# A change to a kernel

A Trainium2 kernel in Tile for eight cores. Each change is traced through the code before it is run; then its result is given, and at the end why.

## The inputs

From the reference program:

~~~python
kernel_name = 'mk_seq_postln_d1_jaxref_r8_5652fb'
~~~

The reference program's inputs, by name, type and shape, before any split over the cores:

~~~text
L0_attn_x: bfloat16 [4, 1024, 128]
L0_attn_Wq: bfloat16 [128, 128]
L0_attn_Wk: bfloat16 [128, 128]
L0_attn_Wv: bfloat16 [128, 128]
L0_attn_Wo: bfloat16 [128, 128]
L0_attn_W_down_kv: bfloat16 [128, 32]
L0_attn_W_up_k: bfloat16 [32, 128]
L0_attn_W_up_v: bfloat16 [32, 128]
L0_ffn_w_router: bfloat16 [128, 8]
L0_ffn_fc1_w: bfloat16 [8, 128, 256]
L0_ffn_fc2_w: bfloat16 [8, 128, 128]
L0_ffn_gate_w: bfloat16 [128, 256]
L0_ffn_up_w: bfloat16 [128, 256]
L0_ffn_down_w: bfloat16 [256, 128]
~~~

## The kernel

This version passes the check below.

~~~python
import numpy as np
from concourse import bass, mybir
FP = mybir.dt.float32
FR = mybir.dt.float32r
BF = mybir.dt.bfloat16
HF = mybir.dt.float16
ET = mybir.EngineType
U32 = mybir.dt.uint32
ACT = mybir.ActivationFunctionType
ALU = mybir.AluOpType
S = 1024
D = 128
NH = 16
HD = 8
OWN = 512
NB = 4
C = 0.01 * 0.01
SCALE = float(1.0 / (np.sqrt(np.float32(D)) + 1e-8))
EPS = 1e-5
SHIFT = 12.0
TINY = 1e-9
def input_shard_spec():
    return {"L0_attn_x": (("core_a", "core_b"), None, None)}
def _consts():
    c = np.zeros((2, 128, 4), np.float32)
    for h, sgn in ((0, -1.0), (1, 1.0)):
        c[h, :, 0] = sgn * C
        c[h, :, 1] = -512.0 * C
        c[h, :, 2] = sgn * 512.0
    m = np.zeros((128, 72), np.float32)
    p = np.arange(128)
    for j in range(8):
        m[:, j] = (p // 8) % 8 == j
    m[:, 16] = -0.5
    for h in range(16):
        m[:, 20 + h] = p // 8 == h
    for j in range(4):
        for e in range(9):
            m[32 * j + e, 36 + 9 * j + e] = 1.0
    m[:, 8:16] = np.arange(8)[None, :]
    return c, m
def kernel(tc, ins, outs):
    nc = tc.nc
    x = ins["L0_attn_x"]
    out = outs[0]
    groups = [list(range(8))]
    c_np, m_np = _consts()
    cst_d = nc.inline_tensor(c_np, "own_consts")
    msk_d = nc.inline_tensor(m_np, "own_masks")
    with (
        tc.sbuf_pool(name="w", bufs=1) as w,
        tc.sbuf_pool(name="work", bufs=2) as wk,
        tc.psum_pool(name="ps_s", bufs=2) as ps_s,
        tc.psum_pool(name="ps_o", bufs=1) as ps_o,
        tc.psum_pool(name="ps_m", bufs=3) as ps_m,
    ):
        def mtile(dtype=FP):
            return ps_m.tile([128, 1024 if dtype in (BF, HF) else 512], dtype, name="m", tag="m")
        def stile():
            return ps_s.tile([128, 2, 512], FP, name="sc", tag="sc")
        xa = w.tile([128, 2, NB, D], BF, name="xa")
        xo = w.tile([128, NB, D], BF, name="xo")
        cst = w.tile([128, 4], FP, name="cst")
        msk = w.tile([128, 72], FP, name="msk")
        wq = w.tile([128, D], BF, name="wq")
        wkk = w.tile([128, D], BF, name="wkk")
        wv = w.tile([128, D], BF, name="wv")
        wo = w.tile([128, D], BF, name="wo")
        wd = w.tile([128, 32], BF, name="wd")
        wu = w.tile([32, 2, D], BF, name="wu")
        wr = w.tile([128, 8], BF, name="wr")
        fc1 = w.tile([128, 8, 256], BF, name="fc1")
        fc2 = w.tile([128, 8, 128], BF, name="fc2")
        gw = w.tile([128, 2, 256], BF, name="gw")
        dw = w.tile([128, 2, 128], BF, name="dw")
        half_g = nc.gpsimd.partition_id() % 2
        half_p = nc.tensor.partition_id() % 2
        with tc.manual_schedule(engines={ET.SP}):
            nc.sync.dma_start(out=xa[:], in_=x[0].rearrange("(h p i) d -> p h i d", h=2, i=4))
            nc.sync.dma_start(out=wq[:], in_=ins["L0_attn_Wq"][:, :])
            nc.sync.dma_start(out=wd[:], in_=ins["L0_attn_W_down_kv"][:, :])
            nc.sync.dma_start(out=wu[:, 0, :], in_=ins["L0_attn_W_up_k"][:, :])
            nc.sync.dma_start(out=wu[:, 1, :], in_=ins["L0_attn_W_up_v"][:, :])
            half = nc.sync.partition_id() % 2
            nc.sync.dma_start(out=cst[:], in_=cst_d[bass.ds(half, 1), :, :].rearrange("o p c -> (o p) c"))
            nc.sync.dma_start(out=wo[:], in_=ins["L0_attn_Wo"][:, :])
            nc.sync.dma_start(out=xo[:], in_=x[0, bass.ds(half * OWN, OWN), :].rearrange("(i p) d -> p i d", p=128))
            nc.sync.dma_start(out=wr[:], in_=ins["L0_ffn_w_router"][:, :])
            nc.sync.dma_start(out=gw[:, 0, :], in_=ins["L0_ffn_gate_w"][:, :])
            nc.sync.dma_start(out=gw[:, 1, :], in_=ins["L0_ffn_up_w"][:, :])
            nc.sync.dma_start(out=fc1[:], in_=ins["L0_ffn_fc1_w"][:, :, :].rearrange("e d i -> d e i"))
            nc.sync.dma_start(out=dw[:], in_=ins["L0_ffn_down_w"][:, :].rearrange("(k i) d -> i k d", k=2))
            nc.sync.dma_start(out=fc2[:], in_=ins["L0_ffn_fc2_w"][:, :, :].rearrange("e i d -> i e d"))
        iod = w.tile([128, 128], FP, name="iod")
        iot = w.tile([128, 512], FP, name="iot")
        zero = w.tile([128, 512], HF, name="zero")
        vx = w.tile([128, 8, NH, 32], HF, name="vx")
        sel = w.tile([128, 36], FR, name="sel")
        wd_r = w.tile([128, 32], FR, name="wd_r")
        wu_r = w.tile([32, 256], FR, name="wu_r")
        wq_r = w.tile([128, D], FR, name="wq_r")
        wo_r = w.tile([128, D], FR, name="wo_r")
        wr_r = w.tile([128, 8], FR, name="wr_r")
        ident = w.tile([128, 128], BF, name="ident")
        ident_h = w.tile([128, 128], HF, name="ident_h")
        ident_r = w.tile([128, 128], FR, name="ident_r")
        ea = w.tile([128, OWN], FP, name="ea")
        eb = w.tile([128, OWN], FP, name="eb")
        ek = w.tile([128, OWN], FP, name="ek")
        dd = w.tile([128, 128], FP, name="dd")
        jnk = w.tile([128, 1], FP, name="jnk")
        kA = w.tile([128, OWN], FR, name="kA")
        kB = w.tile([128, OWN], FR, name="kB")
        kO = w.tile([128, OWN], FR, name="kO")
        qf = w.tile([128, OWN], FP, name="qf")
        qv = w.tile([128, 2, OWN], FP, name="qv")
        qm = w.tile([128, NB, 3, 8, 128], FR, name="qm")
        wkvT = w.tile([128, 128], FR, name="wkvT")
        wlT = w.tile([32, 128], FR, name="wlT")
        wkvr = w.tile([128, 2, 128], FR, name="wkvr")
        xoT = w.tile([128, OWN], FR, name="xoT")
        xtT = w.tile([128, OWN], FR, name="xtT")
        stg = w.tile([128, 128], FP, name="stg")
        def masks(I, v, gp):
            src = qv[:, v, I * 128:(I + 1) * 128] if v < 2 else qv[:, bass.ds(1 - half_g, 1), I * 128:(I + 1) * 128].rearrange("p o t -> p (o t)")
            nc.gpsimd.tensor_tensor(qm[:, I, v, 4 * gp:4 * gp + 4], src.unsqueeze(1).to_broadcast([128, 4, 128]),
                                    msk[:, 4 * gp:4 * gp + 4].unsqueeze(2).to_broadcast([128, 4, 128]), ALU.mult)
        def qk(dst, I, J, gp, g, n=512):
            ps = slice(64 * g, 64 * g + 64)
            if J >= 4:
                kk, v = kO[ps, (J - 4) * 128:(J - 3) * 128], 2
            elif J <= I:
                kk, v = kA[ps, J * 128:(J + 1) * 128], 0
            else:
                kk, v = kB[ps, J * 128:(J + 1) * 128], 1
            rhs = qm[ps, I, v, 4 * gp:4 * gp + 4, :].rearrange("p j t -> p (j t)")
            nc.tensor.matmul(dst[:, 0:n], lhsT=kk, rhs=rhs[:, 0:n], start=True, stop=True)
        def lntiles():
            return (wk.tile([128, 6], FP, name="st"), wk.tile([128, 2], FP, name="mv"), wk.tile([128, 1], FP, name="rs"))
        def stats(src, st, mv, rs):
            nc.vector.bn_stats(st[:], src)
            nc.vector.bn_aggr(mv[:], st[:])
            nc.vector.tensor_scalar(mv[:, 1:2], mv[:, 1:2], EPS, None, ALU.add)
            nc.gpsimd.tensor_tensor(rs[:], mv[:, 1:2], msk[:, 16:17], ALU.pow)
        def stats_act(src, st, mv, rs):
            nc.vector.bn_stats(st[:], src)
            nc.vector.bn_aggr(mv[:], st[:])
            nc.scalar.activation(mv[:, 1:2], mv[:, 1:2], ACT.Sqrt, bias=eps_t[:])
            nc.vector.reciprocal(rs[:], mv[:, 1:2])
        eps_t = w.tile([128, 1], FP, name="eps_t")
        def send(I, mine):
            every = wk.tile([128, 8, 128], BF, name="every", bufs=4)
            with tc.collective(replica_groups=groups, shared_outs=[every[:]], sems=1) as cc:
                (recv,) = cc.sems
                cc.remote_dma_broadcast_einops(every[:], mine[:], remote_sem=recv, repeat="R p f -> S p R f")
                cc.wait_inc(recv, 16, acquire=[every[:]])
            ov = out[:, :, :].rearrange("b (h i p) d -> i p (b h) d", h=2, i=4)
            nc.sync.dma_start(out=ov[I], in_=every[:])
        slot = [0]
        delayed = {}
        def at_slot(s, fn):
            delayed.setdefault(max(s, slot[0] + 1), []).append(fn)
        rcs = w.tile([128, NB, NH], FP, name="rcs")
        vmx = w.tile([128, 1], FP, name="vmx")
        okc = w.tile([128, 4], FP, name="okc")
        okv = w.tile([128, NB * NH], FP, name="okv")
        okw = w.tile([128, NB * NH], FP, name="okw")
        okb = w.tile([128, 2], BF, name="okb")
        oka = w.tile([128, 8, 2], BF, name="oka")
        oneb = w.tile([128, 1], BF, name="oneb")
        flm = w.tile([1, 1], FP, name="flm")
        fl = w.tile([1, 1], mybir.dt.int32, name="fl")
        def check_v():
            nc.vector.tensor_reduce(vmx[:], vx[:, :, :, 0:HD], mybir.AxisListType.XYZ, ALU.max, apply_absolute_value=True)
            nc.gpsimd.tensor_scalar(okc[:, 0:1], vmx[:], 6e4, None, ALU.is_le)
            nc.gpsimd.tensor_scalar(okc[:, 1:2], vmx[:], 1e-2, None, ALU.is_ge)
            nc.gpsimd.tensor_tensor(okc[:, 0:1], okc[:, 0:1], okc[:, 1:2], ALU.mult)
        def check_den():
            f = rcs[:].rearrange("p i h -> p (i h)")
            nc.gpsimd.tensor_scalar(okv[:], f, 500.0, None, ALU.is_le)
            nc.gpsimd.tensor_scalar(okw[:], f, 1e-9, None, ALU.is_gt)
            nc.gpsimd.tensor_tensor(okv[:], okv[:], okw[:], ALU.mult)
            nc.gpsimd.tensor_tensor(okv[:], okv[:], okc[:, 0:1].to_broadcast([128, NB * NH]), ALU.mult)
            n = NB * NH
            while n > 2:
                n //= 2
                nc.gpsimd.tensor_tensor(okv[:, 0:n] if n > 2 else okb[:], okv[:, 0:n], okv[:, n:2 * n], ALU.mult)
            with tc.collective(replica_groups=groups, shared_outs=[oka[:]], sems=1) as cc:
                (recv,) = cc.sems
                cc.remote_dma_broadcast_einops(oka[:], okb[:], remote_sem=recv, repeat="R p f -> S p R f")
                cc.wait_inc(recv, 16, acquire=[oka[:]])
        def flag_mm(p):
            nc.tensor.matmul(p, lhsT=oneb[:], rhs=oka[:].rearrange("p r f -> p (r f)"), start=True, stop=True)
        def flag_vec(p):
            nc.vector.tensor_reduce(flm[:], p, mybir.AxisListType.X, ALU.min)
            nc.vector.tensor_scalar(fl[:], flm[:], 127.5, None, ALU.is_lt)
        def head(O, I):
            Osb = wk.tile([128, 512], FR, name="Osb")
            if I < NB - 1:
                nc.vector.tensor_scalar(Osb[:], O[:], TINY, None, ALU.add)
            else:
                nc.scalar.activation(Osb[:], O[:], ACT.Copy, bias=TINY)
            return Osb
        def gather(I, Osb):
            pa = mtile()
            for b in range(4):
                nc.tensor.matmul(pa[:, b * 36:(b + 1) * 36], lhsT=Osb[:, b * 128:(b + 1) * 128], rhs=sel[:], start=True, stop=True)
            pv = pa[:, 0:144].rearrange("p (h e) -> p h e", h=NH)
            at = wk.tile([128, NH, HD], FR, name="at")
            rc = rcs[:, I, :]
            nc.vector.reciprocal(rc, pv[:, :, HD])
            nc.vector.tensor_mul(at[:], pv[:, :, 0:HD], rc.unsqueeze(2).to_broadcast([128, NH, HD]))
            return at
        def trans(dst_r, dst_h, src):
            p1 = mtile(FR)
            nc.tensor.transpose(p1[:, 0:128], src, ident_r[:])
            nc.vector.tensor_copy(dst_r[:], p1[:, 0:128])
            if dst_h is not None:
                nc.vector.tensor_copy(dst_h[:], dst_r[:])
        def wo_y(xi, aT, y):
            p2 = mtile()
            nc.tensor.matmul(p2[:, 0:128], lhsT=aT[:], rhs=wo_r[:], start=True, stop=True)
            nc.vector.tensor_add(y[:], p2[:, 0:128], xi)
        class Router:
            def __init__(self, wsc, wdt):
                t = lambda n, f, d=FP: wk.tile([128, f], d, name=n)
                self.lg, self.m8, self.ix = t("lg", 8), t("m8", 8), t("ix", 8, U32)
                self.ixf, self.dlt, self.w1, self.w2 = t("ixf", 2), t("dlt", 1), t("w1", 1), t("w2", 1)
                self.Wa, self.Wb = t("Wa", 8), t("Wb", 8)
                self.W = wk.tile([128, 8], wdt, name="W%d" % (wdt == HF))
                self.wsc = wsc
            def mm(self, x1Tr):
                p4 = mtile()
                nc.tensor.matmul(p4[:, 0:8], lhsT=x1Tr[:], rhs=wr_r[:], start=True, stop=True)
                nc.vector.tensor_copy(self.lg[:], p4[:, 0:8])
                nc.vector.max(self.m8[:], self.lg[:])
                nc.vector.tensor_sub(self.dlt[:], self.m8[:, 0:1], self.m8[:, 1:2])
                nc.vector.max_index(self.ix[:], self.m8[:], self.lg[:])
                nc.vector.tensor_copy(self.ixf[:], self.ix[:, 0:2])
            def tanh(self):
                nc.scalar.activation(self.dlt[:], self.dlt[:], ACT.Tanh, scale=0.5)
            def weights(self):
                s = self.wsc
                nc.vector.tensor_scalar(self.w1[:], self.dlt[:], s, s, ALU.mult, ALU.add)
                nc.vector.tensor_scalar(self.w2[:], self.dlt[:], -s, s, ALU.mult, ALU.add)
                nc.vector.tensor_scalar(self.Wa[:], msk[:, 8:16], self.ixf[:, 0:1], self.w1[:], ALU.is_equal, ALU.mult)
                nc.vector.tensor_scalar(self.Wb[:], msk[:, 8:16], self.ixf[:, 1:2], self.w2[:], ALU.is_equal, ALU.mult)
                nc.vector.tensor_add(self.W[:], self.Wa[:], self.Wb[:])
        def fc1mm(b, k, part, dst, x1T):
            if b < 4:
                l = fc1[:, 2 * b + k, part * 128:(part + 1) * 128]
            else:
                l = gw[:, part, k * 128:(k + 1) * 128]
            nc.tensor.matmul(dst[:, part * 256 + k * 128:part * 256 + (k + 1) * 128], lhsT=l, rhs=x1T[:], start=True, stop=True)
        def post(I, at):
            yield None
            at = gather(I, at)
            yield None
            aT = wk.tile([128, 128], FR, name="aT")
            trans(aT, None, at[:].rearrange("p h d -> p (h d)"))
            yield None
            y = wk.tile([128, 128], FP, name="y")
            wo_y(xo[:, I, :], aT, y)
            st, mv, rs = lntiles()
            stats(y[:], st, mv, rs)
            yield None
            yield None
            x1 = wk.tile([128, 128], FR, name="x1")
            nc.vector.tensor_scalar(x1[:], y[:], mv[:, 0:1], rs[:], ALU.subtract, ALU.mult)
            yield None
            x1Tr = wk.tile([128, 128], FR, name="x1Tr")
            x1T = wk.tile([128, 128], HF, name="x1T")
            trans(x1Tr, x1T, x1[:])
            yield None
            yield None
            R = Router(0.25, FP)
            R.mm(x1Tr)
            aa = wk.tile([128, 5, 256], BF, name="aa")
            acc = wk.tile([128, 128], FP, name="acc")
            acc2 = wk.tile([128, 128], FP, name="acc2")
            yield 110
            def silu(b, ph, first):
                th = wk.tile([128, 256], FP, name="th")
                nc.scalar.activation(th[:], ph[:, 0:256], ACT.Tanh, scale=0.5)
                if first:
                    R.tanh()
                u = wk.tile([128, 256], FP, name="u")
                nc.vector.scalar_tensor_tensor(u[:], th[:], 1.0, ph[:, 0:256], ALU.add, ALU.mult)
                nc.vector.tensor_mul(aa[:, b, :], u[:], ph[:, 256:512])
                if first:
                    R.weights()
            fin = {}
            for i, b in enumerate((4, 0, 1, 2, 3)):
                ph = mtile()
                for k in range(2):
                    for part in range(2):
                        fc1mm(b, k, part, ph, x1T)
                        if not (k == 1 and part == 1):
                            yield 107
                fin[b] = slot[0]
                at_slot(slot[0] + 1, lambda b=b, ph=ph, i=i: silu(b, ph, i == 0))
                yield 107
            for bb in (4, 0, 2):
                while slot[0] < fin[{4: 4, 0: 1, 2: 3}[bb]] + 3:
                    yield None
                py = mtile()
                if bb == 4:
                    for k in range(2):
                        nc.tensor.matmul(py[:, 0:128], lhsT=aa[:, 4, k * 128:(k + 1) * 128], rhs=dw[:, k, :], start=(k == 0), stop=(k == 1))
                    nc.vector.scalar_tensor_tensor(acc[:], py[:, 0:128], 0.5, x1[:], ALU.mult, ALU.add)
                    yield 214
                else:
                    for q in range(4):
                        e = bb * 2 + q
                        nc.tensor.matmul(py[:, q * 128:(q + 1) * 128], lhsT=aa[:, e // 2, (e % 2) * 128:(e % 2) * 128 + 128], rhs=fc2[:, e, :], start=True, stop=True)
                        yield 107
                    for q in range(4):
                        e = bb * 2 + q
                        if e == 0:
                            nc.vector.tensor_scalar(acc2[:], py[:, 0:128], R.W[:, 0:1], None, ALU.mult)
                        else:
                            a = acc2 if e % 2 == 0 else acc
                            nc.vector.scalar_tensor_tensor(a[:], py[:, q * 128:(q + 1) * 128], R.W[:, e:e + 1], a[:], ALU.mult, ALU.add)
            nc.vector.tensor_add(acc[:], acc[:], acc2[:])
            st, mv, rs = lntiles()
            stats(acc[:], st, mv, rs)
            yield None
            yield None
            mine = wk.tile([128, 128], BF, name="mine", bufs=4)
            nc.vector.tensor_scalar(mine[:], acc[:], mv[:, 0:1], rs[:], ALU.subtract, ALU.mult)
            send(I, mine)
        def tail(xi, at, finish, fast):
            nc.scalar.activation(jnk[:], jnk[:], ACT.Sqrt)
            yield
            if fast:
                at = gather(3, at)
                check_den()
            aT = wk.tile([128, 128], FR, name="aT")
            trans(aT, None, at[:].rearrange("p h d -> p (h d)"))
            yield
            y = wk.tile([128, 128], FP, name="y")
            wo_y(xi, aT, y)
            st, mv, rs = lntiles()
            stats_act(y[:], st, mv, rs)
            nc.scalar.activation(jnk[:], jnk[:], ACT.Silu)
            yield
            x1 = wk.tile([128, 128], FR, name="x1")
            nc.vector.tensor_scalar(x1[:], y[:], mv[:, 0:1], rs[:], ALU.subtract, ALU.mult)
            yield
            x1Tr = wk.tile([128, 128], FR, name="x1Tr")
            x1T = wk.tile([128, 128], HF, name="x1T")
            p1 = mtile(FR)
            nc.tensor.transpose(p1[:, 0:128], x1[:], ident_r[:])
            nc.vector.tensor_copy(x1Tr[:], p1[:, 0:128])
            nc.scalar.activation(x1T[:], x1Tr[:], ACT.Copy)
            R = Router(0.5, HF)
            R.mm(x1Tr)
            aa = wk.tile([128, 5, 256], BF, name="aa")
            s1 = stile()
            s2 = stile()
            banks = {4: mtile()[:], 0: mtile()[:], 1: mtile()[:], 2: s1[:, 0, :], 3: s2[:, 0, :]}
            wb = [s1[:, 1, :], s2[:, 1, :]]
            acc = ps_o.tile([128, 512], FP, name="O")
            ths = {}
            order = (4, 0, 1, 2, 3)
            for b in order:
                for k in range(2):
                    for part in range(2):
                        fc1mm(b, k, part, banks[b], x1T)
                th = wk.tile([128, 256], BF, name="tht", bufs=5)
                nc.scalar.activation(th[:], banks[b][:, 0:256], ACT.Silu)
                ths[b] = th
                if b == 4:
                    R.tanh()
            def gate(b):
                nc.vector.tensor_mul(aa[:, b, :] if b == 4 else ths[b][:], ths[b][:], banks[b][:, 256:512])
            nc.scalar.activation(jnk[:], jnk[:], ACT.Sqrt)
            gate(4)
            R.weights()
            for e in range(8):
                nc.tensor.matmul(wb[e // 4][:, (e % 4) * 128:(e % 4 + 1) * 128], lhsT=R.W[:, e:e + 1].to_broadcast([128, 128]), rhs=ident_h[:], start=True, stop=True)
            A = acc[:, 0:128]
            nc.tensor.matmul(A, lhsT=ident_r[:], rhs=x1[:], start=True, stop=False)
            gate(0)
            gate(1)
            for k in range(2):
                nc.tensor.matmul(A, lhsT=aa[:, 4, k * 128:(k + 1) * 128], rhs=dw[:, k, :], start=False, stop=False)
            def fold(b):
                nc.vector.tensor_mul(aa[:, b, :], ths[b][:], wb[b // 2][:, (b % 2) * 256:(b % 2 + 1) * 256])
                for k in range(2):
                    nc.tensor.matmul(A, lhsT=aa[:, b, k * 128:(k + 1) * 128], rhs=fc2[:, 2 * b + k, :], start=False, stop=(b == 3 and k == 1))
            fold(0)
            gate(2)
            fold(1)
            gate(3)
            fold(2)
            fold(3)
            st, mv, rs = lntiles()
            if fast:
                pf = mtile()
                flag_mm(pf[0:1, 0:16])
            stats_act(A, st, mv, rs)
            mine = wk.tile([128, 128], BF, name="mine", bufs=4)
            nc.vector.tensor_scalar(mine[:], A, mv[:, 0:1], rs[:], ALU.subtract, ALU.mult)
            finish(mine)
            if fast:
                flag_vec(pf[0:1, 0:16])
        with tc.manual_schedule(engines={ET.PE, ET.Activation, ET.DVE, ET.Pool}):
            nc.scalar.dma_start(out=wkk[:], in_=ins["L0_attn_Wk"][:, :])
            nc.scalar.dma_start(out=wv[:], in_=ins["L0_attn_Wv"][:, :])
            nc.scalar.dma_start(out=msk[:], in_=msk_d[:, :])
            nc.gpsimd.iota(iod[:], pattern=[[-1, 128]], base=0, channel_multiplier=1, allow_small_or_imprecise_dtypes=True)
            nc.vector.memset(jnk[:], 0.0)
            nc.vector.memset(zero[:], 0.0)
            nc.vector.memset(eps_t[:], EPS)
            nc.vector.memset(oneb[:], 1.0)
            nc.scalar.activation(jnk[:], jnk[:], ACT.Exp)
            nc.gpsimd.iota(iot[:], pattern=[[1, 512]], base=0, channel_multiplier=0, allow_small_or_imprecise_dtypes=True)
            nc.vector.tensor_scalar(ident[:], iod[:], 0.0, None, ALU.is_equal)
            nc.vector.tensor_scalar(stg[:], iod[:], 0.0, None, ALU.max)
            nc.vector.tensor_scalar(ident_r[:], iod[:], 0.0, None, ALU.is_equal)
            nc.vector.tensor_scalar(ident_h[:], iod[:], 0.0, None, ALU.is_equal)
            nc.gpsimd.memset(vx[:, 0:4], 0.0)
            nc.vector.memset(vx[:, 4:8], 0.0)
            nc.gpsimd.memset(vx[:, :, :, HD:HD + 1], 1.0)
            nc.gpsimd.tensor_copy(sel[:], msk[:, 36:72])
            nc.gpsimd.tensor_copy(wq_r[:], wq[:])
            nc.gpsimd.tensor_copy(wd_r[:], wd[:])
            nc.gpsimd.tensor_copy(wu_r[:, 0:128], wu[:, 0, :])
            nc.gpsimd.tensor_copy(wu_r[:, 128:256], wu[:, 1, :])
            ptx = stile()
            ptx2 = stile()
            O0 = ps_o.tile([128, 512], FP, name="O")
            def junk(O, n, start=False):
                nc.tensor.matmul(O[:, 512 - n:512], lhsT=zero[:, 0:128], rhs=zero[:, 0:n], start=start, stop=False, skip_group_check=True)
            def xtrans(p, h):
                for i in range(NB):
                    src = xa[:, bass.ds(h, 1), i, :].rearrange("p o d -> p (o d)")
                    nc.tensor.matmul(p[:, 0, i * 128:(i + 1) * 128], lhsT=src, rhs=ident[:], start=True, stop=True)
            def xevac(dst, p):
                nc.scalar.activation(dst[:].rearrange("p (t i) -> p i t", i=4), p[:, 0, :].rearrange("p (i t) -> p i t", i=4), ACT.Copy)
            junk(O0, 512, True)
            for _ in range(6):
                junk(O0, 368)
            pw = mtile()
            xtrans(ptx, half_p)
            xevac(xoT, ptx)
            nc.tensor.matmul(pw[:, 0:128], lhsT=wkk[:], rhs=ident[:], start=True, stop=False)
            nc.tensor.matmul(pw[:, 0:128], lhsT=wv[:], rhs=ident[:], start=False, stop=True)
            nc.vector.tensor_copy(wkvT[:], pw[:, 0:128])
            xtrans(ptx2, 1 - half_p)
            nc.scalar.activation(eb[:, 0:128], iot[:, 0:128], ACT.Exp, scale=C)
            xevac(xtT, ptx2)
            nc.scalar.activation(ea[:], iot[:], ACT.Exp, scale=-C)
            pw2 = mtile()
            nc.tensor.matmul(pw2[0:32, 0:128], lhsT=wd_r[:], rhs=wkvT[:], start=True, stop=True)
            nc.vector.tensor_copy(wlT[:], pw2[0:32, 0:128])
            pq = mtile()
            nc.tensor.matmul(pq[:], lhsT=wq_r[:], rhs=xoT[:], start=True, stop=True)
            nc.scalar.activation(eb[:, 128:512], iot[:, 128:512], ACT.Exp, scale=C)
            nc.scalar.activation(dd[:], stg[:], ACT.Exp, scale=-2.0 * C)
            pw3 = mtile()
            nc.tensor.matmul(pw3[:, 0:256], lhsT=wlT[:], rhs=wu_r[:], start=True, stop=True)
            def stt(j, src):
                nc.vector.scalar_tensor_tensor(qm[:, 0, 1, j, :], src[:, 0:128], msk[:, j:j + 1], eb[:, 0:128], ALU.mult, ALU.mult)
            stt(0, pq)
            nc.vector.tensor_copy(wkvr[:, 0, :], pw3[:, 0:128])
            junk(O0, 256)
            pk = mtile()
            nc.tensor.matmul(pk[:, 0:384], lhsT=wkvr[:, 0, :], rhs=xoT[:, 128:512], start=True, stop=True)
            for j in range(1, 4):
                stt(j, pq)
            nc.scalar.activation(qf[:], pq[:], ACT.Copy)
            nc.scalar.activation(ek[:], iot[:], ACT.Exp, scale=cst[:, 0:1], bias=cst[:, 1:2])
            nc.vector.tensor_mul(kB[:, 128:256], pk[:, 0:128], ea[:, 128:256])
            nc.vector.tensor_copy(wkvr[:, 1, :], pw3[:, 128:256])
            pk2 = mtile()
            nc.tensor.matmul(pk2[:], lhsT=wkvr[:, 0, :], rhs=xtT[:], start=True, stop=True)
            for j in range(4, 8):
                stt(j, qf)
            nc.vector.tensor_mul(kB[:, 256:512], pk[:, 128:384], ea[:, 256:512])
            nc.gpsimd.tensor_mul(qv[:, 0, :], qf[:], ea[:])
            nc.gpsimd.tensor_mul(qv[:, 1, :], qf[:], eb[:])
            for I, v in ((0, 2), (0, 0), (1, 2), (1, 1), (1, 0)):
                masks(I, v, 0)
                masks(I, v, 1)
                if I == 0 and v == 0:
                    nc.gpsimd.tensor_copy(wo_r[:], wo[:])
                    nc.gpsimd.tensor_copy(wr_r[:], wr[:])
            tiles = []
            jorder = {0: [1, 2, 3, 4, 5, 6, 7, 0], 1: [4, 5, 6, 7, 0, 2, 3, 1], 2: [4, 5, 6, 7, 0, 1, 3, 2], 3: [4, 5, 6, 7, 0, 1, 2, 3]}
            for I in range(NB):
                for J in jorder[I]:
                    tiles += [(I, J, 0), (I, J, 1)]
            N = len(tiles)
            Os, sds, scs, Ps = {}, {}, {}, {}
            pds = {}
            def diag(I, gp, gg):
                if I not in sds:
                    sds[I] = wk.tile([128, 4, 512], FP, name="sd")
                pd = mtile()
                qk(pd[:], I, I, gp, gg)
                nc.vector.tensor_mul(sds[I][:, 2 * gp + gg, :].rearrange("p (j t) -> p j t", j=4), pd[:].rearrange("p (j t) -> p j t", j=4),
                                     dd[:].unsqueeze(1).to_broadcast([128, 4, 128]))
            def emit_qk(t):
                I, J, gp = tiles[t]
                if I == J:
                    return
                sc = stile()
                scs[t] = sc
                for n in (256, 512):
                    for gg in range(2):
                        qk(sc[:, gg, :], I, J, gp, gg, n)
            def emit_exp(t):
                I, J, gp = tiles[t]
                P = wk.tile([128, 2, 4, 128], HF, name="P", bufs=4)
                src = sds[I][:, 2 * gp:2 * gp + 2, :] if I == J else scs.pop(t)[:]
                nc.scalar.activation(P[:].rearrange("p a j t -> p (a j t)"), src.rearrange("p a t -> p (a t)"), ACT.Exp, scale=SCALE, bias=-SHIFT)
                Ps[t] = P
            def emit_av(t):
                I, J, gp = tiles[t]
                fresh = I not in Os
                if fresh:
                    Os[I] = ps_o.tile([128, 512], FP, name="O")
                O, P = Os[I], Ps.pop(t)
                for gg in range(2):
                    for j in range(4):
                        b = 2 * gg + gp
                        nc.tensor.matmul(O[32 * j:32 * j + 32, b * 128:(b + 1) * 128], lhsT=vx[:, J, 4 * b + j, :], rhs=P[:, gg, j, :], start=fresh and gg == 0, stop=(t % 16 >= 14), tile_position=(0, 32 * j), skip_group_check=True)
            def setup2():
                pv = mtile()
                for i in range(NB):
                    nc.tensor.matmul(pv[:, i * 128:(i + 1) * 128], lhsT=xoT[:, i * 128:(i + 1) * 128], rhs=wkvr[:, 1, :], start=True, stop=True)
                nc.vector.tensor_copy(vx[:, 0:4, :, 0:HD], pv[:].rearrange("p (i h d) -> p i h d", i=4, h=NH))
                nc.vector.tensor_mul(kO[:], pk2[:], ek[:])
                yield None
                pv = mtile()
                for i in range(NB):
                    nc.tensor.matmul(pv[:, i * 128:(i + 1) * 128], lhsT=xtT[:, i * 128:(i + 1) * 128], rhs=wkvr[:, 1, :], start=True, stop=True)
                nc.vector.tensor_copy(vx[:, 4:8, :, 0:HD], pv[:].rearrange("p (i h d) -> p i h d", i=4, h=NH))
                yield None
                pk3 = mtile()
                nc.tensor.matmul(pk3[:], lhsT=wkvr[:, 0, :], rhs=xoT[:], start=True, stop=True)
                nc.vector.tensor_mul(kA[:], pk3[:], eb[:])
                yield None
            gens = []
            budget = [0]
            def fillers():
                for fn in delayed.pop(slot[0], []):
                    fn()
                for g in list(gens):
                    while budget[0] > 0:
                        c = next(g, "end")
                        if c == "end":
                            gens.remove(g)
                            break
                        if c is None:
                            break
                        budget[0] -= c
            emit_qk(0)
            emit_qk(1)
            gens.append(setup2())
            avp = 0
            for t in range(N):
                I, J, gp = tiles[t]
                r = t % 16
                slot[0] = t
                emit_exp(t)
                if t + 2 < N:
                    emit_qk(t + 2)
                lag = 2 if t < 4 else (1 if t < 8 or r < 3 else 0)
                while avp <= t - lag:
                    emit_av(avp)
                    if avp % 16 == 15:
                        Ip = tiles[avp][0]
                        if Ip < NB - 1:
                            gens.append(post(Ip, head(Os[Ip], Ip)))
                    avp += 1
                b0 = budget[0] = 550
                fillers()
                r0 = 6 if I == 0 else 4
                if r - r0 in (0, 2, 4, 6):
                    diag(I, (r - r0) // 4, (r - r0) // 2 % 2)
                    budget[0] -= 263
                if t == 40:
                    check_v()
                if I + 2 < NB and r >= 10:
                    masks(I + 2, (2, 1, 0)[(r - 10) // 2], r % 2)
            at3 = head(Os[3], 3)
            tg = tail(xo[:, 3, :], at3, lambda m: send(3, m), True)
            while gens or delayed:
                slot[0] += 1
                next(tg, None)
                budget[0] = 1000
                fillers()
            for _ in tg:
                pass
        mineall = w.tile([128, NB, 128], BF, name="mineall")
        everyall = w.tile([128, 8, NB, 128], BF, name="everyall")
        def slow():
            qmf = qm[:].rearrange("p a b c d -> p (a b c d)").bitcast(FP)
            ks = w.tile([128, 2 * OWN], FR, name="ks")
            vs = w.tile([128, 8, D], FR, name="vs")
            dk = qmf[:, 0:1024]
            ms = qmf[:, 1024:2048]
            dec = qmf[:, 2048:3072]
            s1 = qmf[:, 3072:4096]
            P = w.tile([128, 2 * OWN], FR, name="Pslow")
            PT = w.tile([128, 8, 128], FR, name="PT")
            qh = w.tile([128, 128], FR, name="qh")
            nb = w.tile([128, 1], FP, name="nb")
            den = w.tile([128, 1], FP, name="den")
            ats = w.tile([128, NH, HD], FR, name="ats")
            sc = stile()
            nc.tensor.matmul(sc[:, 0, :], lhsT=wkvr[:, 0, :], rhs=xoT[:], start=True, stop=True)
            nc.tensor.matmul(sc[:, 1, :], lhsT=wkvr[:, 0, :], rhs=xtT[:], start=True, stop=True)
            nc.vector.tensor_copy(ks[:], sc[:].rearrange("p a t -> p (a t)"))
            for J in range(8):
                pv = mtile()
                xT = xoT if J < 4 else xtT
                nc.tensor.matmul(pv[:, 0:128], lhsT=xT[:, (J % 4) * 128:(J % 4 + 1) * 128], rhs=wkvr[:, 1, :], start=True, stop=True)
                nc.vector.tensor_copy(vs[:, J, :], pv[:, 0:128])
            for a in range(2):
                nc.gpsimd.iota(dk[:, a * 512:(a + 1) * 512], pattern=[[-1, 512]], base=0, channel_multiplier=1, allow_small_or_imprecise_dtypes=True)
            nc.vector.tensor_scalar(dk[:, 512:1024], dk[:, 512:1024], cst[:, 2:3], None, ALU.add)
            with tc.For_i(0, NB, 1) as I:
                nc.scalar.activation(dec[:], dk[:], ACT.Abs)
                nc.scalar.activation(dec[:], dec[:], ACT.Exp, scale=-C)
                nc.vector.tensor_scalar(dk[:], dk[:], 128.0, None, ALU.add)
                with tc.For_i(0, NH, 1) as h:
                    nc.vector.tensor_scalar(qh[:], qf[:, bass.ds(I * 128, 128)], msk[:, bass.ds(h + 20, 1)], None, ALU.mult)
                    sc = stile()
                    for a in range(2):
                        nc.tensor.matmul(sc[:, a, :], lhsT=qh[:], rhs=ks[:, a * 512:(a + 1) * 512], start=True, stop=True)
                    nc.vector.tensor_scalar(s1[:], sc[:].rearrange("p a t -> p (a t)"), SCALE, None, ALU.mult)
                    nc.vector.tensor_tensor(ms[:], s1[:], s1[:], ALU.is_equal)
                    nc.vector.memset(P[:].bitcast(FP), -1e4)
                    nc.vector.copy_predicated(P[:].bitcast(FP), ms[:].bitcast(U32), s1[:])
                    nc.vector.tensor_scalar(s1[:], P[:].bitcast(FP), -1e4, 1e4, ALU.max, ALU.min)
                    nc.vector.tensor_mul(s1[:], s1[:], dec[:])
                    nc.vector.tensor_scalar(s1[:], s1[:], -1e4, 1e4, ALU.max, ALU.min)
                    nc.vector.tensor_reduce(nb[:], s1[:], mybir.AxisListType.X, ALU.max, negate=True)
                    nc.scalar.activation(P[:], s1[:], ACT.Exp, bias=nb[:], accum_out=den[:])
                    nc.vector.reciprocal(den[:], den[:])
                    for a in range(2):
                        pt = mtile(FR)
                        for j in range(4):
                            J = 4 * a + j
                            nc.tensor.transpose(pt[:, j * 128:(j + 1) * 128], P[:, J * 128:(J + 1) * 128], ident_r[:])
                        nc.vector.tensor_copy(PT[:, 4 * a:4 * a + 4, :].rearrange("p j t -> p (j t)"), pt[:, 0:512])
                    po = mtile()
                    for J in range(8):
                        nc.tensor.matmul(po[:, 0:HD], lhsT=PT[:, J, :], rhs=vs[:, J, bass.ds(h * HD, HD)], start=(J == 0), stop=(J == 7))
                    nc.vector.tensor_scalar(ats[:, bass.ds(h, 1), :].rearrange("p o d -> p (o d)"), po[:, 0:HD], den[:], None, ALU.mult)
                xi = xo[:, bass.ds(I, 1), :].rearrange("p o d -> p (o d)")
                mo = mineall[:, bass.ds(I, 1), :].rearrange("p o d -> p (o d)")
                for _ in tail(xi, ats, lambda m: nc.vector.tensor_copy(mo, m[:]), False):
                    pass
            with tc.collective(replica_groups=groups, shared_outs=[everyall[:]], sems=1) as cc:
                (recv,) = cc.sems
                cc.remote_dma_broadcast_einops(everyall[:], mineall[:], remote_sem=recv, repeat="R p i f -> S p R i f")
                cc.wait_inc(recv, 16, acquire=[everyall[:]])
            nc.sync.dma_start(out=out[:, :, :].rearrange("b (h i p) d -> p (b h) i d", h=2, i=4), in_=everyall[:])
        rv = nc.values_load(fl[0:1, 0:1], min_val=0, max_val=1)
        with tc.If(rv > 0):
            slow()
~~~

## The check

Each version is built for the chip and then run in the instruction-level simulator with its race detector on. The run must end, and the outputs must be finite and agree with the reference within bounds. A version can fail by a data race, a semaphore race, a deadlock, NaN or inf, wrong values, a read of memory that it has not written, or a refusal by the build. The simulator fills memory that was never written with NaN and refuses most reads of bytes that still belong to an earlier tile. Tile gives a tile its slot at its first write; tiles of one tag take their slots in the order in which the code first writes them, while other ready work may be reordered; a deadlock over slots is found when the kernel is built. The race detector takes semaphore waits and drains, with what follows from them, as order. Queue order serves between TensorE's matmuls and transposes, except in the row-tile case below; on another engine it does not order a compute instruction's write after an earlier compute instruction's read, whatever the distance. It also counts as data races, when nothing orders them, two engines on one PSUM bank and 32-partition quadrant, reads included; two matmuls from different row tiles of one tiling mode into one bank and quadrant; and two Pool instructions in which different Q7 cores both read or both write the same 16 partitions, the cores being counted from each operand's start partition. A wait on an engine's compute instruction covers its earlier compute instructions. Most reads of SBUF or PSUM bytes last written under another tensor's name are refused, padding included.

## Change 1, to the kernel above

~~~diff
--- before.py
+++ after.py
@@ -121,6 +121,7 @@
         xoT = w.tile([128, OWN], FR, name="xoT")
         xtT = w.tile([128, OWN], FR, name="xtT")
         stg = w.tile([128, 128], FP, name="stg")
+        qe = w.tile([128, 128], FP, name="qe")
         def masks(I, v, gp):
             src = qv[:, v, I * 128:(I + 1) * 128] if v < 2 else qv[:, bass.ds(1 - half_g, 1), I * 128:(I + 1) * 128].rearrange("p o t -> p (o t)")
             nc.gpsimd.tensor_tensor(qm[:, I, v, 4 * gp:4 * gp + 4], src.unsqueeze(1).to_broadcast([128, 4, 128]),
@@ -272,7 +273,6 @@
             x1T = wk.tile([128, 128], HF, name="x1T")
             trans(x1Tr, x1T, x1[:])
             yield None
-            yield None
             R = Router(0.25, FP)
             R.mm(x1Tr)
             aa = wk.tile([128, 5, 256], BF, name="aa")
@@ -301,7 +301,7 @@
                 at_slot(slot[0] + 1, lambda b=b, ph=ph, i=i: silu(b, ph, i == 0))
                 yield 107
             for bb in (4, 0, 2):
-                while slot[0] < fin[{4: 4, 0: 1, 2: 3}[bb]] + 3:
+                while slot[0] < fin[{4: 4, 0: 1, 2: 3}[bb]] + 2:
                     yield None
                 py = mtile()
                 if bb == 4:
@@ -330,19 +330,28 @@
             nc.vector.tensor_scalar(mine[:], acc[:], mv[:, 0:1], rs[:], ALU.subtract, ALU.mult)
             send(I, mine)
         def tail(xi, at, finish, fast):
-            nc.scalar.activation(jnk[:], jnk[:], ACT.Sqrt)
+            nc.scalar.activation(jnk[:], jnk[:], ACT.Silu)
             yield
+            def warm(n):
+                if fast:
+                    for _ in range(n):
+                        junk(jb, 512, True)
+            if fast:
+                jb = ps_o.tile([128, 512], FP, name="O")
             if fast:
                 at = gather(3, at)
-                check_den()
+                warm(2)
             aT = wk.tile([128, 128], FR, name="aT")
             trans(aT, None, at[:].rearrange("p h d -> p (h d)"))
+            warm(1)
             yield
             y = wk.tile([128, 128], FP, name="y")
             wo_y(xi, aT, y)
             st, mv, rs = lntiles()
-            stats_act(y[:], st, mv, rs)
-            nc.scalar.activation(jnk[:], jnk[:], ACT.Silu)
+            warm(4)
+            stats(y[:], st, mv, rs)
+            if fast:
+                check_den()
             yield
             x1 = wk.tile([128, 128], FR, name="x1")
             nc.vector.tensor_scalar(x1[:], y[:], mv[:, 0:1], rs[:], ALU.subtract, ALU.mult)
@@ -373,7 +382,8 @@
                 if b == 4:
                     R.tanh()
             def gate(b):
-                nc.vector.tensor_mul(aa[:, b, :] if b == 4 else ths[b][:], ths[b][:], banks[b][:, 256:512])
+                eng = nc.vector
+                eng.tensor_tensor(aa[:, b, :] if b == 4 else ths[b][:], ths[b][:], banks[b][:, 256:512], ALU.mult)
             nc.scalar.activation(jnk[:], jnk[:], ACT.Sqrt)
             gate(4)
             R.weights()
@@ -381,20 +391,16 @@
                 nc.tensor.matmul(wb[e // 4][:, (e % 4) * 128:(e % 4 + 1) * 128], lhsT=R.W[:, e:e + 1].to_broadcast([128, 128]), rhs=ident_h[:], start=True, stop=True)
             A = acc[:, 0:128]
             nc.tensor.matmul(A, lhsT=ident_r[:], rhs=x1[:], start=True, stop=False)
-            gate(0)
-            gate(1)
+            for b in range(4):
+                gate(b)
             for k in range(2):
                 nc.tensor.matmul(A, lhsT=aa[:, 4, k * 128:(k + 1) * 128], rhs=dw[:, k, :], start=False, stop=False)
             def fold(b):
                 nc.vector.tensor_mul(aa[:, b, :], ths[b][:], wb[b // 2][:, (b % 2) * 256:(b % 2 + 1) * 256])
                 for k in range(2):
                     nc.tensor.matmul(A, lhsT=aa[:, b, k * 128:(k + 1) * 128], rhs=fc2[:, 2 * b + k, :], start=False, stop=(b == 3 and k == 1))
-            fold(0)
-            gate(2)
-            fold(1)
-            gate(3)
-            fold(2)
-            fold(3)
+            for b in range(4):
+                fold(b)
             st, mv, rs = lntiles()
             if fast:
                 pf = mtile()
@@ -457,28 +463,23 @@
             nc.vector.tensor_copy(wlT[:], pw2[0:32, 0:128])
             pq = mtile()
             nc.tensor.matmul(pq[:], lhsT=wq_r[:], rhs=xoT[:], start=True, stop=True)
-            nc.scalar.activation(eb[:, 128:512], iot[:, 128:512], ACT.Exp, scale=C)
-            nc.scalar.activation(dd[:], stg[:], ACT.Exp, scale=-2.0 * C)
             pw3 = mtile()
             nc.tensor.matmul(pw3[:, 0:256], lhsT=wlT[:], rhs=wu_r[:], start=True, stop=True)
-            def stt(j, src):
-                nc.vector.scalar_tensor_tensor(qm[:, 0, 1, j, :], src[:, 0:128], msk[:, j:j + 1], eb[:, 0:128], ALU.mult, ALU.mult)
-            stt(0, pq)
-            nc.vector.tensor_copy(wkvr[:, 0, :], pw3[:, 0:128])
-            junk(O0, 256)
+            nc.vector.tensor_mul(qe[:], pq[:, 0:128], eb[:, 0:128])
+            nc.scalar.activation(wkvr[:, 0, :], pw3[:, 0:128], ACT.Copy)
+            nc.scalar.activation(qf[:], pq[:], ACT.Copy)
             pk = mtile()
             nc.tensor.matmul(pk[:, 0:384], lhsT=wkvr[:, 0, :], rhs=xoT[:, 128:512], start=True, stop=True)
-            for j in range(1, 4):
-                stt(j, pq)
-            nc.scalar.activation(qf[:], pq[:], ACT.Copy)
+            def masks0(gp):
+                nc.vector.tensor_mul(qm[:, 0, 1, 4 * gp:4 * gp + 4], qe[:].unsqueeze(1).to_broadcast([128, 4, 128]),
+                                     msk[:, 4 * gp:4 * gp + 4].unsqueeze(2).to_broadcast([128, 4, 128]))
+            masks0(0)
+            nc.vector.tensor_mul(kB[:, 128:256], pk[:, 0:128], ea[:, 128:256])
+            nc.scalar.activation(eb[:, 128:512], iot[:, 128:512], ACT.Exp, scale=C)
+            nc.scalar.activation(wkvr[:, 1, :], pw3[:, 128:256], ACT.Copy)
+            masks0(1)
+            nc.vector.tensor_mul(kB[:, 256:512], pk[:, 128:384], ea[:, 256:512])
             nc.scalar.activation(ek[:], iot[:], ACT.Exp, scale=cst[:, 0:1], bias=cst[:, 1:2])
-            nc.vector.tensor_mul(kB[:, 128:256], pk[:, 0:128], ea[:, 128:256])
-            nc.vector.tensor_copy(wkvr[:, 1, :], pw3[:, 128:256])
-            pk2 = mtile()
-            nc.tensor.matmul(pk2[:], lhsT=wkvr[:, 0, :], rhs=xtT[:], start=True, stop=True)
-            for j in range(4, 8):
-                stt(j, qf)
-            nc.vector.tensor_mul(kB[:, 256:512], pk[:, 128:384], ea[:, 256:512])
             nc.gpsimd.tensor_mul(qv[:, 0, :], qf[:], ea[:])
             nc.gpsimd.tensor_mul(qv[:, 1, :], qf[:], eb[:])
             for I, v in ((0, 2), (0, 0), (1, 2), (1, 1), (1, 0)):
@@ -502,13 +503,15 @@
                 qk(pd[:], I, I, gp, gg)
                 nc.vector.tensor_mul(sds[I][:, 2 * gp + gg, :].rearrange("p (j t) -> p j t", j=4), pd[:].rearrange("p (j t) -> p j t", j=4),
                                      dd[:].unsqueeze(1).to_broadcast([128, 4, 128]))
+            used = [0]
             def emit_qk(t):
                 I, J, gp = tiles[t]
                 if I == J:
                     return
                 sc = stile()
                 scs[t] = sc
-                for n in (256, 512):
+                dup = 0 if t < 2 else int(400 - used[0])
+                for n in ((dup,) if dup > 60 else ()) + (512,):
                     for gg in range(2):
                         qk(sc[:, gg, :], I, J, gp, gg, n)
             def emit_exp(t):
@@ -538,6 +541,7 @@
                 for i in range(NB):
                     nc.tensor.matmul(pv[:, i * 128:(i + 1) * 128], lhsT=xtT[:, i * 128:(i + 1) * 128], rhs=wkvr[:, 1, :], start=True, stop=True)
                 nc.vector.tensor_copy(vx[:, 4:8, :, 0:HD], pv[:].rearrange("p (i h d) -> p i h d", i=4, h=NH))
+                nc.scalar.activation(dd[:], stg[:], ACT.Exp, scale=-2.0 * C)
                 yield None
                 pk3 = mtile()
                 nc.tensor.matmul(pk3[:], lhsT=wkvr[:, 0, :], rhs=xoT[:], start=True, stop=True)
@@ -545,9 +549,10 @@
                 yield None
             gens = []
             budget = [0]
-            def fillers():
+            def late():
                 for fn in delayed.pop(slot[0], []):
                     fn()
+            def fillers():
                 for g in list(gens):
                     while budget[0] > 0:
                         c = next(g, "end")
@@ -558,6 +563,8 @@
                             break
                         budget[0] -= c
             emit_qk(0)
+            pk2 = mtile()
+            nc.tensor.matmul(pk2[:], lhsT=wkvr[:, 0, :], rhs=xtT[:], start=True, stop=True)
             emit_qk(1)
             gens.append(setup2())
             avp = 0
@@ -576,13 +583,15 @@
                         if Ip < NB - 1:
                             gens.append(post(Ip, head(Os[Ip], Ip)))
                     avp += 1
-                b0 = budget[0] = 550
-                fillers()
+                budget[0] = 550
+                late()
                 r0 = 6 if I == 0 else 4
                 if r - r0 in (0, 2, 4, 6):
                     diag(I, (r - r0) // 4, (r - r0) // 2 % 2)
                     budget[0] -= 263
-                if t == 40:
+                fillers()
+                used[0] = 550 - budget[0]
+                if t == 13:
                     check_v()
                 if I + 2 < NB and r >= 10:
                     masks(I + 2, (2, 1, 0)[(r - 10) // 2], r % 2)
@@ -592,6 +601,7 @@
                 slot[0] += 1
                 next(tg, None)
                 budget[0] = 1000
+                late()
                 fillers()
             for _ in tg:
                 pass
~~~

### Trace

1. Hunks in order.
   - `qe` is a new 512-byte tile.
   - `post` loses one `yield None` before `R.mm`, and its wait becomes `fin + 2`.
   - `tail` starts with Silu, allocates `jb` under tag "O", adds `warm`, uses `stats` (Pool pow) for the first norm, and moves `check_den`.
   - `gate` is spelled `tensor_tensor`, and all gates precede all folds.
   - Setup: `stt` is replaced by `qe` and `masks0`, both `wkvr` copies go to ScalarE, and the `eb`, `dd`, `ek` and `pk2` lines move.
   - `emit_qk` gets a computed `dup` width.
   - `late()` is split from `fillers`, `diag` now precedes `fillers`, and `check_v` moves to t=13.

2. New setup operands. `qe = pq[:, 0:128] * eb[:, 0:128]` has one PSUM input, and `eb[:, 0:128]` is written by the earlier ScalarE Exp with `scale=C`. `masks0(gp)` writes `qm[:, 0, 1, 4*gp:4*gp+4]`, shape [128,4,128], from broadcast `qe` and `msk`, both in SBUF from partition 0. The product pq*msk*eb equals that of the old `stt`, for j=0..3 and then 4..7. `emit_qk(0)` reads gp 0 and `emit_qk(1)` gp 1; both are written before.

3. Does any moved producer come after its reader?
   - `eb[:, 128:512]` is written before `qv[:, 1]` (Pool) and before `kA` (setup2, third part, t=2).
   - `ek` is written before `kO` at t=0.
   - `wkvr[:, 1]` is written before setup2's value matmuls.
   - `dd` is written in setup2's second part at t=1; its first reader is `diag` at r=6.
   - `kB[:, 128:256]` serves J=1, and `kB[:, 256:512]` serves J=2 and 3.
   - `kO` is first needed by tile 6, issued at t=4.

   Every reader follows its writer.

4. Tag "m" in setup, three slots. The first writes run pw, pw2, pq, pw3, pk, pk2. `pk` can take a slot from pw or pw2, whose readers `wkvT` and `wlT` are earlier. `pk2` now follows `emit_qk(0)`; by then pq (qe, qf), pw3 (both copies) and pk (both `kB` products) have had their last readers issued. VectorE and ScalarE both read pq's bank; Tile's same-bank tracking orders two engines within a tensor. In setup2 `pk2` and `pv` are live together, then `kO` frees `pk2`. Nothing waits on a later instruction.

5. Can the new order of `late`, `diag` and `fillers` leave three live "m" tiles while a fourth is written? Take post(2), appended at t=48.
   - Yields: t=48 first, 49 gather, 50 trans, 51 wo_y, 52 empty, 53 x1, 54 trans, 55 `R.mm`.
   - t=55: 550-110=440; block 4 takes four matmuls (12 left), then block 0 one (-95). fin[4]=55; two tiles are live.
   - t=56 (r=8): `late` runs silu(4) and frees one; `diag` uses one and evacuates it; with 287 left block 0 finishes, fin[0]=56.
   - t=57: silu(0); block 1 finishes, fin[1]=57; block 2 gets two matmuls.
   - t=58 (r=10): silu(1), diag, block 2 finishes, block 3 gets one; two are live.
   - t=59: silu(2); block 3 finishes, fin[3]=59; `py` for 4 is allowed since 59 >= 57, then `py` for 0 since 59 >= 57+2. Live: block 3's tile and one `py`.
   - t=60: silu(3); bb=0 finishes; bb=2 needs 61.
   - t=61: bb=2, stats. t=63: `mine`, `send`, end.

   At most two tiles are live when another is asked for. Posts 0 and 1 have the same r values.

6. Does `fin + 2` read `aa` before silu is issued? Silu is put at fin+1 and `late()` runs at the start of that slot, so `aa` and `R.W` are written before the earliest slot that reads them. bb=0 needs blocks 0 and 1 and bb=2 blocks 2 and 3, in that order. The write precedes.

7. At t=63 `gens` and `delayed` are empty, so the final while loop is not entered and `for _ in tg` runs all of `tail`. `jb` is first written by `warm(2)`, after `gather(3, at)`. Its tag "O" has one slot; O3's last reader is `head(O, 3)`, issued before `tail`. The last junk write is in `warm(4)`; `acc` first writes later on TensorE. `junk` is bound before the fast call and only called when `fast`. `zero` is a VectorE memset of 512 columns. `jb` is never read, so its values do not matter.

8. First norm in `tail`. `stats` adds EPS, then Pool raises to -0.5 with `msk[:, 16:17]`, giving `rs` as in `post`. The mv column is overwritten with variance+EPS and only column 0 is used afterwards. In the slow loop the same lines run without `jb`. All Pool operands start at partition 0, so each core keeps its own partitions. `check_den` reads `rcs`: columns for I=0..2 come from earlier posts and I=3 from the gather above it. `okc` comes from `check_v` at t=13, after `vx` was filled at t=0 and t=1.

9. Gates and folds. Three "m" tiles hold banks 4, 0, 1; `p1` and `p4` were evacuated before. All gates are issued before `pf = mtile()`. TensorE issues fc1, wb, the identity into A, block 4, then folds; VectorE issues gate 4, weights, gates, folds. Each fold matmul needs only a product already ahead of it. `gate` has one PSUM input. Only A is an accumulation group in its bank, so no other `first_mm` clears its bits there.

10. `emit_qk` width. `used[0] = 550 - budget[0]` is never below 0, so dup is at most 400, inside 512. Trips: t=0 uses used=0, dup=400; after t=6 (diag only, 550-287=263) dup=137; after t=55 used=645, dup negative and skipped. The duplicate writes columns 0:dup with start=True, then the 512 pass overwrites the whole bank with start=True, so the values are right. gg=0 and gg=1 are different row tiles but write banks `sc[:, 0]` and `sc[:, 1]`, and each bank sees one row tile until ScalarE has read it.

11. Is an odd width such as 137 legal for a float32r moving operand? Every earlier float32r width here is even: 8, 36, 128, 256, 384, 512. The Trainium skill's matmul limit is 512 output columns in one bank, which 137 keeps; on an odd float32r count it does not say. No printed line shows a rule refusing it, but this remains open rather than closed.

12. Weighing. Slot order, writers before readers, bank use and numeric equivalence hold on the trips run by hand. The riskiest new access is `jb` on the single "O" slot between O3 and `acc`; `head` issued before `tail` and TensorE order close it. The one remaining exposure is a build refusal of the odd float32r widths. The forecast is a pass, with that refusal as the main alternative.

Verdict before the run: it passes the check (chance of passing: 60 in 100).

### Result

The version passed the check.

## Why change 1 passed

A near version deadlocked:

~~~text
concourse.bass_interp.DeadlockException: Deadlock detected!
Tile m_781 (needed by I-782, InstMatmult from kernel.py::138) is waiting for a slot of tag 'm' (without tag= or offset=, a tile's tag is its name) of pool 'ps_m' (bufs=3); all of that tag's slots are held by m_749, m_774, m_779.
If the tiles on a line above must be live at the same time, raise bufs= for their tag or give some of them another tag.
Core 0, ins I-783, InstTensorTensor from kernel.py::504 deadlocked waiting for instruction I-782, InstMatmult from kernel.py::138 to complete in instruction I-783
[cut]
~~~

From that version to this one:

~~~diff
--- before.py
+++ after.py
@@ -504,4 +504,5 @@
                 nc.vector.tensor_mul(sds[I][:, 2 * gp + gg, :].rearrange("p (j t) -> p j t", j=4), pd[:].rearrange("p (j t) -> p j t", j=4),
                                      dd[:].unsqueeze(1).to_broadcast([128, 4, 128]))
+            used = [0]
             def emit_qk(t):
                 I, J, gp = tiles[t]
@@ -510,5 +511,6 @@
                 sc = stile()
                 scs[t] = sc
-                for n in (() if t < 2 else (512 if t < 10 or t % 16 in (0, 1, 2, 3, 15) else 320,)) + (512,):
+                dup = 0 if t < 2 else int(400 - used[0])
+                for n in ((dup,) if dup > 60 else ()) + (512,):
                     for gg in range(2):
                         qk(sc[:, gg, :], I, J, gp, gg, n)
@@ -548,7 +550,8 @@
             gens = []
             budget = [0]
-            def fillers():
+            def late():
                 for fn in delayed.pop(slot[0], []):
                     fn()
+            def fillers():
                 for g in list(gens):
                     while budget[0] > 0:
@@ -581,11 +584,13 @@
                             gens.append(post(Ip, head(Os[Ip], Ip)))
                     avp += 1
-                b0 = budget[0] = 550
-                fillers()
+                budget[0] = 550
+                late()
                 r0 = 6 if I == 0 else 4
                 if r - r0 in (0, 2, 4, 6):
                     diag(I, (r - r0) // 4, (r - r0) // 2 % 2)
                     budget[0] -= 263
-                if t == 40:
+                fillers()
+                used[0] = 550 - budget[0]
+                if t == 13:
                     check_v()
                 if I + 2 < NB and r >= 10:
@@ -597,4 +602,5 @@
                 next(tg, None)
                 budget[0] = 1000
+                late()
                 fillers()
             for _ in tg:
~~~

The easiest place to break is tag `m`: three slots shared by `diag` and `post`. A slot is held until its readers are done, and `silu` is issued only by `at_slot(slot[0] + 1, ...)`.

The near version called `fillers()` with the full 550 before `diag`. `post(0)` is appended at t=15, so `R.mm` falls at t=22. At t=24 (r=8), after `silu(0)`, the fillers end block 1, issue all of block 2 and one matmul of block 3. Three tiles then wait for later `silu` calls, and `diag` asks for a fourth. The message fits: I-782 waits for `m_781`, and I-783 is `diag`'s `InstTensorTensor`. Likely `m_749`, `m_774` and `m_779` are blocks 1, 2 and 3. The releasing `silu` stands later in program order, behind I-783 on VectorE.

Here `late()` runs, then `diag`, then `budget[0] -= 263`, then `fillers()`. Recounted for post(0), the three-tile moment moves to t=25 (r=9), which has no `diag`. At t=26 `late()` issues `silu(1)` and `silu(2)` before `diag` writes `pd`. The rule, from the code and the message: in this pinned order, no request for a tag may come while every one of its slots holds a tile whose reader stands, on its engine, behind an instruction that waits for that request.

On a chip. No chip run of this version is shown, and a pass in the simulator leaves that open.

The trace in hindsight. Step 5 decided it, on shifted slots. "Take post(2), appended at t=48" is false: at t=47 r=15 gives lag 0, so tile 47's `emit_av` appends it then. `R.mm` is at t=54, a `diag` slot. Blocks 4 and 0 end at 55, 1 and 2 at 57, 3 at 58; three tiles are held after t=57. "t=63: `mine`, `send`, end" is false: t=62. The conclusion survives, since the third tile is asked for with two live and `silu` precedes the next `diag`.

Step 10's "after t=55 used=645" is false: 642, still skipped.

The result settles step 11's doubt for the builder: computed widths, 137 among them, were accepted.

To carry over. When filler work and a fixed request share a small slot tag, count from the exact slot at which the generator is appended, and list the tiles whose readers are still deferred at each fixed request.
